# A change to a kernel

A Trainium2 kernel in raw Bass. Each change is traced through the code before it is run; then its result is given, and at the end why.

## The inputs

The reference program's inputs, by name, type and shape:

~~~text
x: float32 [3125, 64]
src: int32 [100000]
dst: int32 [100000]
edge_attr_64: float32 [100000, 64]
edge_type_16: int32 [100000]
edge_type_32: int32 [100000]
edge_weight: float32 [100000]
edge_weight1: float32 [100000, 1]
L0_gnn_W: float32 [64, 64]
L0_gnn_b: float32 [64]
L1_gnn_W: float32 [64, 64]
L1_gnn_b: float32 [64]
L1_gnn_eps: float32 []
L2_gnn_basis: float32 [30, 64, 64]
L2_gnn_coeff: float32 [32, 30]
L2_gnn_self_weight: float32 [64, 64]
L2_gnn_bias: float32 [64]
L3_gnn_weight: float32 [16, 64, 64]
~~~

## The kernel

This version passes the check below. Parts that the changes do not touch are left out, as marked.

~~~python
import concourse.bass as bass
from concourse import mybir
from contextlib import ExitStack
def gnn_stack(nc, x, src, dst, edge_attr, etype16, etype32, weight0, weight3,
              W0, b0, W1, b1, eps1, basis, coeff, self_w, b2, W3, out):
    fp32, bf16, i32, fp16 = mybir.dt.float32, mybir.dt.bfloat16, mybir.dt.int32, mybir.dt.float16
    ALU, ACT, AX = mybir.AluOpType, mybir.ActivationFunctionType, mybir.AxisListType
    P = 128
    N, D = x.shape
    E = src.shape[0]
    R2, NB = coeff.shape
    R3 = W3.shape[0]
    HALF = P // 2
    SLOTS = -(-E // P)
# ... lines 15 to 17 left out
    C = 23
    PAIRS = SLOTS // (2 * C)
    assert PAIRS * 2 * C == SLOTS
    COLS = -(-N // P)
    NPAD = COLS * P
    LASTROWS = N - (COLS - 1) * P
    G = 5
    NG = COLS // G
    GW = G * D
    HC = 2 * COLS
    HCH = COLS
    LN_EPS = 1e-5
# ... lines 30 to 38 stand in the diff
    INEXACT = dict(allow_small_or_imprecise_dtypes=True)
# ... lines 40 to 55 stand in the diff
    table0 = dram("table0", [NPAD, D])
    table1 = dram("table1", [NPAD, D])
    table2 = dram("table2", [NPAD * R2, D])
    table3 = dram("table3", [NPAD * R3, D])
# ... lines 60 to 64 left out
    def halves(vec):
# ... lines 66 to 70 left out
    with ctx:
        def sb(name, shape, dt=fp32):
            return ctx.enter_context(nc.sbuf_tensor(name, shape, dt))
        def sem(name):
            return ctx.enter_context(nc.semaphore(name))
        src_i = sb("src_i", [P, SLOTS + 2 * C], i32)
        dst_i = sb("dst_i", [P, SLOTS], i32)
        rows2 = sb("rows2", [P, SLOTS + 2 * C], i32)
        rows3 = sb("rows3", [P, SLOTS + 2 * C], i32)
        key_i = sb("key_i", [P, SLOTS], i32)
        src_lo, src_hi, dst_lo, dst_hi = (sb(n, [P, SLOTS], bf16) for n in ("src_lo", "src_hi", "dst_lo", "dst_hi"))
        edge_w = sb("edge_w", [P, SLOTS])
# ... lines 83 to 98 stand in the diff
        upper = sb("upper", [P, P])
        ones = sb("ones", [P, P])
        zero_b = sb("zero_b", [P, HALF], bf16)
        feats = sb("feats", [P, COLS, D])
        side = sb("side", [P, COLS, D])
        aggT = sb("aggT", [D, G * P])
        part_hm = sb("part_hm", [P, G, 2 * D], bf16)
# ... lines 106 to 112 stand in the diff
        tail_sum = sb("tail_sum", [P, D])
        carry_hot = sb("carry_hot", [P, NPAD])
        next_i = sb("next_i", [P, 1], i32)
        last_dst, goes_on, eps_sb, eps1p = (sb(n, [P, 1]) for n in ("last_dst", "goes_on", "eps_sb", "eps1p"))
        (deg_out, out_sqrt, out_scale, deg_in, has_in, in_clip, in_sqrt, in_scale, in_inv, col_tot, col_cum,
         end_f, end_up) = (sb(n, [P, COLS]) for n in (
# ... lines 119 to 134 left out
        rel2, rel3, self3 = ([sb(f"{n}_{part}", [P, w], bf16) for part in ("h", "m", "x")]
# ... lines 136 to 141 left out
        hot_src = [in_ytile(0, bf16), in_ytile(1, bf16),
                   ends_sum[:, :, :].rearrange("p c f -> p (c f)").bitcast(bf16).rearrange("p (c e) -> p c e", e=P)]
        ramp_src = in_ytile(2, fp16)
        psA = ctx.enter_context(nc.psum_tensor("psA", [P, 4 * BANK], fp32))
        psB = ctx.enter_context(nc.psum_tensor("psB", [P, 4 * BANK], fp32))
        keep = psB[:, 0:KF * C].rearrange("p (f t) -> p f t", t=C)
        weights = psA[:, 0:SLOTS]
        attr_ps = psA[:, 0:C * D]
# ... lines 150 to 155 stand in the diff
        tot_ps = psA[:, 2 * BANK + D:2 * BANK + D + COLS]
        carry_ps = psB[:, 0:COLS * D]
        turn_ps = psA[0:D, 2 * BANK:2 * BANK + G * P]
        turn_parts = psA[:, 2 * BANK:2 * BANK + G * P].bitcast(bf16).rearrange("p (k n) -> p k n", k=2)
        def lin_ps(q):
            return psA[:, (q % 2) * BANK:(q % 2) * BANK + GW]
        def y_ps(h):
            return psB[:, (h % 2) * 2 * BANK:(h % 2 + 1) * 2 * BANK]
        def over_cols(v, n):
            return v.unsqueeze(2).broadcast_to([P, n, D])
        def cube(t):
            return t.rearrange("p (c f) -> p c f", f=D)
# ... lines 168 to 171 left out
        s_pool = sem("ramps_made")
# ... lines 173 to 192 left out
        s_zero = sem("keep_zeroed")
# ... lines 194 to 199 stand in the diff
        s_rep = sem("nodes_replicated")
# ... lines 201 to 223 left out
        s_wparts = sem("weight_parts_ready")
        s_wt = sem("weights_multiplied")
        s_wc = sem("weights_copied")
        s_y = sem("table_product")
        s_yc = sem("table_copied")
        s_yst = [sem(f"wide_table_stored{y}") for y in range(Y)]
        s_out = sem("output_stored")
        s_go = sem("chunk_started")
        LAYER_ROWS = [src_i, src_i, rows2, rows3]
# ... lines 233 to 256 stand in the diff
        @block.sync
        def _(sp):
            sp.wait_ge(s_init, INITS)
            for n, h in enumerate(halves(src)):
                sp.dma_start(src_i[n * HALF:(n + 1) * HALF, 0:SLOTS], h).then_inc(s_src, 16)
            sp.dma_start(feats[:, 0:COLS - 1, :], by_col(x[0:(COLS - 1) * P, :])).then_inc(s_x, 16)
            sp.dma_start(feats[0:LASTROWS, COLS - 1, :], x[(COLS - 1) * P:N, :]).then_inc(s_x, 16)
            for n, h in enumerate(halves(dst)):
                sp.dma_start(dst_i[n * HALF:(n + 1) * HALF, :], h).then_inc(s_dst, 16)
            after = dst[SLOTS:SLOTS + E_HALF].rearrange("(p t) -> p t", t=SLOTS)
            sp.dma_start(next_i[0:HALF, :], after[:, 0:1], allow_slow_non_contiguous=True).then_inc(s_dst, 16)
            after = dst[HI0 + SLOTS:E].rearrange("(p t) -> p t", t=SLOTS)
            sp.dma_start(next_i[HALF:P - 1, :], after[:, 0:1], allow_slow_non_contiguous=True).then_inc(s_dst, 16)
# ... lines 270 to 277 left out
            def store_sums(layer):
# ... lines 279 to 282 left out
                def body(trip, last=False):
                    for b in range(2):
                        sp.wait_ge(s_run[b], layer * PAIRS + 1 + trip)
                        sp.dma_start(sums_pt[:, bass.ds(trip * (2 * C * D) + b * C * D, C * D)],
                                     run[b][:, :]).then_inc(s_wr[b], 16)
                        if layer == 1 and not last:
                            load_attr(b, trip * (2 * C * D) + (2 + b) * C * D)
# ... lines 290 to 295 left out
            def store_table(layer):
# ... lines 297 to 303 left out
                rel, before = WIDE[layer]
                wide = tables[layer].rearrange("(n r) f -> n (r f)", r=rel)
                for c in range(COLS):
                    sp.wait_ge(s_yc, halves_before(layer, c + 1))
                    y = (before + c) % Y
                    sp.dma_start(wide[c * P:(c + 1) * P, :], ytiles[:, y, 0:rel * D]).then_inc(s_yst[y], 16)
# ... lines 310 to 316 left out
            sp.dma_start(by_col(out[0:(COLS - 1) * P, :]), feats[:, 0:COLS - 1, :]).then_inc(s_out, 16)
            sp.dma_start(out[(COLS - 1) * P:N, :], feats[0:LASTROWS, COLS - 1, :]).then_inc(s_out, 16)
            sp.wait_ge(s_out, 32)
        @block.gpsimd
        def _(pool):
# ... lines 322 to 332 stand in the diff
            steps = [0]
# ... lines 334 to 337 left out
            def weight_parts(w, value):
                cols = value.shape[1]
                low, high = slice(0, D), slice(D, P)
                rest = run[0]
                for at in range(0, cols, 2 * BANK):
# ... lines 343 to 347 left out
                    link(nc.gpsimd.tensor_tensor(x[low], rest[low, 0:n], m[low], ALU.subtract))
# ... lines 349 to 351 left out
            weight_parts(rel3, rel3_sb[:, :])
# ... lines 353 to 360 stand in the diff
                else:
                    for y in range(Y):
                        pool.wait_ge(s_yst[y], 16 * stored(WIDE[layer][1] + COLS, y))
                def body(trip):
                    for b in range(2):
                        pool.wait_ge(s_idx[b], layer * (PAIRS + 1) + 1 + trip)
# ... lines 367 to 378 stand in the diff
                pool.wait_ge(s_endi, 1)
# ... lines 380 to 382 left out
                for c in range(COLS):
# ... lines 384 to 386 left out
                    ).then_inc(s_end[c // G], 16)
# ... lines 388 to 391 left out
        def _(act):
# ... lines 393 to 400 left out
            for h in range(2):
                half = slice(h * D, (h + 1) * D)
# ... lines 403 to 416 left out
            def spread(layer, trip, b):
                if b or not first(layer, trip):
                    act.wait_ge(s_scan[1 - b], layer * PAIRS + trip + b)
                nc.scalar.copy(keep[:, :, 1:C],
                               same[:, bass.ds(trip * (2 * C) + b * C + 1, C - 1)]
                               .unsqueeze(1).broadcast_to([P, KF, C - 1])).then_inc(s_keep, 1)
            def chunks(layer):
                act.wait_ge(s_zero, layer + 1)
                if layer in (0, 3):
                    act.wait_ge(s_w, 32 if layer == 0 else 64)
# ... lines 427 to 436 stand in the diff
                        next_chunk = (trip, 1) if b == 0 else (trip + 1, 0)
                        if b and isinstance(trip, int) and trip == PAIRS - 1:
                            next_chunk = None
                        if layer == 1:
                            if isinstance(trip, int) and trip == 0 and b == 0:
                                stage_attr(trip, b)
                                spread(layer, trip, b)
                            act.wait_ge(s_used[b], n + 1)
                            nc.scalar.activation(msgT[b][:, :, :], msgT[b][:, :, :], ACT.Relu)\
                                .then_inc(s_moved[b], 1)
                            if next_chunk:
                                stage_attr(*next_chunk)
# ... lines 449 to 458 stand in the diff
                        nc.scalar.copy(run[b][:, :].rearrange("p (t f) -> p f t", f=D),
# ... lines 460 to 466 stand in the diff
                    nc.scalar.activation(in_sqrt[:, :], in_clip[:, :], ACT.Sqrt).then_inc(s_sqrt, 1)
# ... lines 468 to 472 left out
                if layer != 1:
                    nc.scalar.copy(side[:, :, :].rearrange("p c f -> p (c f)"), carry_ps).then_inc(s_csum, 1)
                def turned(g):
                    q = layer * NG + g
                    act.wait_ge(s_xt, q - NG + 1)
                    for k, t in enumerate((hmT, hlT)):
                        nc.scalar.copy(t[:, g * G * P:(g + 1) * G * P], turn_parts[:, k, :]).then_inc(s_xT, 1)
                def table(c):
                    rel, before = WIDE[layer + 1]
# ... lines 482 to 524 left out
        def _(pe):
            def count(base, trip, b):
                pe.wait_ge(s_hot[b], 2 * (base + trip) + 2)
                for s in range(C):
                    last = nc.tensor.matmul(hist, hot_lo[b][:, :, s], hot_hi[b][:, :, s],
# ... lines 530 to 535 left out
            def pick(layer, trip, b):
                n = pick_number(layer, trip, b)
                start = isinstance(n, int) and n == 0
                def replicate(trip, b):
                    for i in range(PICKS):
                        slot = bass.ds(trip * (2 * C) + (b + 1) * C - PICKS + i, 1)
                        last = nc.tensor.transpose(node_rows[:, i, :], src_c[:, slot].broadcast_to([P, P]),
                                                   ident_h[:, :])
                    last.then_inc(s_rep, 1)
                if isinstance(trip, int) and trip == 0:
                    if not start:
                        pe.wait_ge(s_sel, PICKS * n)
                    replicate(trip, b)
                for j in range(NPP):
                    if j >= 2 or not start:
# ... lines 551 to 564 stand in the diff
                                        skip_group_check=True)
                if not start:
                    last.then_inc(s_cnt64, 1)
            def spread_degrees(n):
                pe.wait_ge(s_deg64, n)
                for h in range(2):
                    last = nc.tensor.matmul(deg_ps[h * HALF:(h + 1) * HALF, :], ident[0:HALF, 0:HALF],
                                            deg64[:, h * HCH:(h + 1) * HCH], start=True, stop=True)
                last.then_inc(s_deg, 1)
# ... lines 574 to 580 left out
            nc.tensor.transpose(psA[0:NB, BANK:BANK + R2], coeff_sb[:, :], ident[0:R2, 0:R2]).then_inc(s_wt, 1)
            PARTS = 4
            for part in range(PARTS):
                count_sources(part + 2, part + 3)
                pe.wait_ge(s_wc, 2)
                for o in range(part * D // PARTS, (part + 1) * D // PARTS):
                    last = nc.tensor.matmul(psB[0:D, o * R2:(o + 1) * R2], basis_sb[:, o:D * D:D], coeffT[:, :],
                                            start=True, stop=True)
            last.then_inc(s_wt, 1)
            count_sources(PARTS + 2, PAIRS)
# ... lines 591 to 593 left out
            pe.wait_ge(s_tparts, 1)
# ... lines 595 to 618 stand in the diff
                    last = nc.tensor.matmul(carry_ps[:, c * D:(c + 1) * D], carry_hot[:, c * P:(c + 1) * P],
                                            tail_sum[:, :], start=True, stop=True)
                last.then_inc(s_carry, 1)
                def turn_sums(g):
# ... lines 623 to 630 left out
                    for j in range(G):
                        last = nc.tensor.transpose(turn_ps[:, j * P:(j + 1) * P],
                                                   cube(agg[q % 2][:, :])[:, j, :], ident[:, :])
                    last.then_inc(s_turn, 1)
                def linear(g):
# ... lines 636 to 642 left out
                    for j in range(G):
                        out_ps = lin_ps(q)[:, j * D:(j + 1) * D]
                        if layer < 2:
# ... lines 646 to 652 stand in the diff
                    pe.wait_ge(s_parts, q - NG + 1)
                    if q > NG:
# ... lines 655 to 657 left out
                    for k, t in enumerate((part_hm, part_hl)):
                        for j in range(G):
                            last = nc.tensor.transpose(turn_parts[:, k, j * P:(j + 1) * P], t[:, j, :],
                                                       ident_b[:, :])
                    last.then_inc(s_xt, 1)
                def table(c):
                    pe.wait_ge(s_xT, 2 * (layer * NG + c // G - NG + 1))
                    rel, _ = WIDE[layer + 1]
                    w = rel2 if layer == 1 else rel3
                    for h in range(rel * D // (2 * BANK)):
                        y = halves_before(layer + 1, c) + h
                        if y >= 2:
# ... lines 670 to 676 stand in the diff
                        turn_sums(g)
                        linear(g)
# ... lines 679 to 685 left out
                pe.wait_ge(s_wparts, 1)
                for g in range(NG):
# ... lines 688 to 690 left out
                    table(c + 1)
                    linear(g + 2)
                    table(c + 2)
                    if g + 1 < NG:
                        turn_parts_of(g + 1)
# ... lines 696 to 704 stand in the diff
            steps = [0]
# ... lines 706 to 713 left out
            def split(nodes, lo, hi):
# ... lines 715 to 717 left out
                link(nc.vector.tensor_scalar(key_i[:, :], nodes, HALF.bit_length() - 1, None,
                                             ALU.logical_shift_right))
                link(nc.vector.tensor_copy(hi[:, :], key_i[:, :]))
            def hot(base, trip, b, lo, hi):
                if not (base == 0 and isinstance(trip, int) and trip == 0):
# ... lines 723 to 729 stand in the diff
            link(nc.vector.tensor_scalar(ident_b[:, :], ramp_f[:, :], part_f[:, 0:1], None, ALU.is_equal))
            link(nc.vector.tensor_copy(ident_h[:, :], ident_b[:, :]))
            nc.vector.tensor_scalar(ident[:, :], ramp_f[:, :], part_f[:, 0:1], None, ALU.is_equal).then_inc(s_const, 1)
            v.wait_ge(s_src, 32)
            split(src_i[:, 0:SLOTS], src_lo, src_hi)
            v.wait_ge(s_pool, 4)
# ... lines 736 to 745 left out
            def stage(layer, b):
                nc.vector.tensor_copy(idx[b][:, :], LAYER_ROWS[layer][:, b * C:(b + 1) * C]).then_inc(s_idx[b], 1)
# ... lines 748 to 752 left out
            for g in range(NG):
                cols = slice(g * G, (g + 1) * G)
                nc.vector.tensor_tensor(side[:, cols, :], feats[:, cols, :], over_cols(out_scale[:, cols], G),
                                        ALU.mult).then_inc(s_scaled, 1)
            def split_parts(h, m, low, value, rest):
                link(nc.vector.tensor_copy(h, value))
# ... lines 759 to 770 stand in the diff
            v.wait_ge(s_dst, 64)
            nc.vector.tensor_tensor(same[:, 1:SLOTS], dst_i[:, 1:SLOTS], dst_i[:, 0:SLOTS - 1],
                                    ALU.is_equal).then_inc(s_same, 1)
            nc.vector.memset(same[:, 0:1], 0.0).then_inc(s_same, 1)
            v.wait_ge(s_same, 2)
            nc.vector.memset(same[HALF:HALF + 1, OVERLAP:OVERLAP + 1], 0.0).then_inc(s_same, 1)
# ... lines 777 to 790 left out
            def place(layer, trip, b, j):
                n = pick_number(layer, trip, b)
                v.wait_ge(s_mul, PICKS * n + 2 * j + 2)
                at = (C - PICKS + 2 * j) * D
                nc.vector.tensor_reduce(got[b][:, at:at + 2 * D].rearrange("p (s f) -> p s f", f=D),
                                        picked(pair_number(b, j)).rearrange("p s k f -> p s f k"),
                                        AX.X, ALU.add).then_inc(s_filled, 1)
            def select(layer, trip, b, slots):
                n = pick_number(layer, trip, b)
                if slots[0] == 0:
                    v.wait_ge(s_rep, n + 1)
                for i in slots:
                    j, s = i // 2, i % 2
                    if i >= HOTS or not (isinstance(n, int) and n == 0):
                        v.wait_ge(s_mul, PICKS * n + i - HOTS + 1)
                    nc.vector.tensor_tensor(
                        hot_src[i % HOTS], node_rows[:, i, :].unsqueeze(1)
# ... lines 808 to 821 stand in the diff
                        if not first(layer, trip):
                            v.wait_ge(s_run[b], n)
                        rows = got[b][:, :].rearrange("p (t f) -> p t f", f=D)
                        msg = msgT[b][:, :, :].rearrange("p f t -> p t f")
                        if layer in (0, 3):
                            nc.vector.tensor_tensor(msg, rows, weights[:, at].unsqueeze(2).broadcast_to([P, C, D]),
                                                    ALU.mult).then_inc(s_used[b], 1)
                        elif layer == 1:
                            v.wait_ge(s_aps, 2 * trip + b + 1)
                            nc.vector.tensor_tensor(msg, rows, attr_ps.rearrange("p (t f) -> p t f", f=D),
# ... lines 832 to 840 stand in the diff
                            v.wait_ge(s_scan[1 - b], n + b)
                        nc.vector.scalar_tensor_tensor(
                            msgT[b][:, :, 0], msgT[1 - b][:, :, C - 1], same[:, bass.ds(trip * (2 * C) + b * C, 1)],
                            msgT[b][:, :, 0], ALU.mult, ALU.add).then_inc(s_mixed, 1)
# ... lines 845 to 863 stand in the diff
                v.wait_ge(s_cnt64, 2)
                nc.vector.tensor_copy(deg64[:, :], hist).then_inc(s_deg64, 1)
# ... lines 866 to 887 left out
            def sum_ends(layer, g):
                q = layer * NG + g
                cols = slice(g * G, (g + 1) * G)
# ... lines 891 to 897 left out
                add = nc.vector.tensor_tensor(a, ends, side[:, cols, :].rearrange("p c f -> p (c f)"), ALU.add)
                if layer in (0, 2):
                    link(add)
                    scale = in_scale if layer == 0 else in_inv
                    add = nc.vector.tensor_tensor(cube(a), cube(a), over_cols(scale[:, cols], G), ALU.mult)
                add.then_inc(s_agg, 1)
            def finish(layer, g):
# ... lines 905 to 933 left out
                nc.vector.tensor_tensor(f, cube(tb[:, :]), over_cols(row_inv[:, :], G), ALU.mult).then_inc(s_new, 1)
                v.wait_ge(s_new, q + 1)
            def feature_parts(layer, g):
# ... lines 937 to 939 left out
                f = feats[:, g * G:(g + 1) * G, :]
                link(split_parts(part_hm[:, :, 0:D], part_hm[:, :, D:2 * D], part_hl[:, :, D:2 * D], f,
                                 cube(ta[:, :])))
                nc.vector.tensor_copy(part_hl[:, :, 0:D], part_hm[:, :, 0:D]).then_inc(s_parts, 1)
            for layer in range(4):
# ... lines 945 to 952 stand in the diff
                    nc.vector.memset(keep[:, :, 0], 0.0).then_inc(s_zero, 1)
                if layer in (0, 2):
                    nc.vector.tensor_tensor(resid[:, :, :], feats[:, :, :],
                                            bias[layer][:, :].unsqueeze(1).broadcast_to([P, COLS, D]),
                                            ALU.add).then_inc(s_resid, 1)
                chunks(layer)
# ... lines 959 to 962 left out
                if layer == 1:
                    v.wait_ge(s_carry, 2)
                    nc.vector.scalar_tensor_tensor(
                        side[:, :, :].rearrange("p c f -> p (c f)"), feats[:, :, :].rearrange("p c f -> p (c f)"),
                        eps1p[:, 0:1], carry_ps, ALU.mult, ALU.add).then_inc(s_csum, 1)
# ... lines 968 to 978 left out
_OUTS = [((3125, 64), 'float32')]
# ... lines 980 to 997 left out
    got = tuple(r.results[0][f"out_{i}_dram"] for i in range(len(_OUTS)))
    return got[0]
~~~

## The check

Each version is built for the chip and then run in the instruction-level simulator with its race detector on. The run must end, and the outputs must be finite and agree with the reference within bounds. A version can fail by a data race, a semaphore race, a deadlock, NaN or inf, wrong values, a read of memory that it has not written, or a refusal by the build. The simulator fills memory that was never written with NaN and refuses most reads of bytes that still belong to an earlier tile. The race detector takes semaphore waits and drains, with what follows from them, as order. Queue order serves between TensorE's matmuls and transposes, except in the row-tile case below; on another engine it does not order a compute instruction's write after an earlier compute instruction's read, whatever the distance. It also counts as data races, when nothing orders them, two engines on one PSUM bank and 32-partition quadrant, reads included; two matmuls from different row tiles of one tiling mode into one bank and quadrant; and two Pool instructions in which different Q7 cores both read or both write the same 16 partitions, the cores being counted from each operand's start partition. A wait on an engine's compute instruction covers its earlier compute instructions. Most reads of SBUF or PSUM bytes last written under another tensor's name are refused, padding included.

## Change 1, to the kernel above

~~~diff
--- before.py
+++ after.py
@@ -30,9 +30,11 @@
     BANK = 512
     KF = BANK // C
     PICKS = 6
+    ALL_PICKS = [PICKS, PICKS, 2, 3]
     NPP = PICKS // 2
     CENTER = NPAD // 2
     HOTS = 3
+    REL_HOTS = {2: 2, 3: 3}
     PICKED_CHUNKS = 2 * PAIRS - 2
     PARAMS = 16 * 12
     INITS = 8
@@ -40,16 +42,13 @@
     Y = 3
     def stored(n, y):
         return (n + Y - 1 - y) // Y
-    def whole(layer, trip, b):
-        return layer > 1 or (isinstance(trip, int) and (trip, b) in ((0, 0), (PAIRS - 1, 1)))
+    def whole(trip, b):
+        return isinstance(trip, int) and (trip, b) in ((0, 0), (PAIRS - 1, 1))
     def rows_in(layer, trip, b):
-        before = sum(C * PAIRS - (PICKS * (PAIRS - 1) if l < 2 else 0) for l in range(layer))
-        if layer < 2:
-            extra = PICKS if b == 0 or whole(layer, trip, b) else 0
-            rows = (C - PICKS) * trip + (C - PICKS + extra + before)
-        else:
-            rows = C * trip + (C + before)
-        return 16 * rows
+        before = sum(C * PAIRS - ALL_PICKS[l] * (PAIRS - 1) for l in range(layer))
+        some = C - ALL_PICKS[layer]
+        extra = ALL_PICKS[layer] if b == 0 or whole(trip, b) else 0
+        return 16 * (some * trip + (some + extra + before))
     assert NG * G == COLS and COLS == 25 and PICKS % 2 == 0 and PICKS % HOTS == 0 and PICKS > HOTS and CENTER <= 2048
     def dram(name, shape):
         return nc.dram_tensor(name, shape, fp32, kind="Internal").ap()
@@ -83,16 +82,28 @@
         same = sb("same", [P, SLOTS])
         idx = [sb(f"idx{b}", [P, C], i32) for b in range(2)]
         got = [sb(f"got{b}", [P, C * D]) for b in range(2)]
-        attr = [sb(f"attr{b}", [P, C * D]) for b in range(2)]
+        attr_mem = sb("attr_mem", [P, 2 * C * D])
+        attr = [attr_mem[:, b * C * D:(b + 1) * C * D] for b in range(2)]
+        masked = attr_mem[:, 0:R2 * D].rearrange("p (r f) -> p r f", f=D)
         msgT = [sb(f"msgT{b}", [P, D, C]) for b in range(2)]
         run = [sb(f"run{b}", [P, C * D]) for b in range(2)]
-        hot_lo = [sb(f"hot_lo{b}", [P, HALF, C], bf16) for b in range(2)]
-        hot_hi = [sb(f"hot_hi{b}", [P, HC, C], bf16) for b in range(2)]
+        HIST = (HALF + HC) * C
+        hist_mem = sb("hist_mem", [P, 3 * HIST], bf16)
+        def hist_low(n):
+            return hist_mem[:, n * HIST:n * HIST + HALF * C].rearrange("p (w t) -> p w t", t=C)
+        def hist_high(n):
+            return hist_mem[:, n * HIST + HALF * C:(n + 1) * HIST].rearrange("p (w t) -> p w t", t=C)
+        hot_lo, hot_hi = [hist_low(0), hist_low(1)], [hist_high(0), hist_high(1)]
+        ramp_lo = hist_low(2)
+        ramp_hi = hist_high(2)
         src_c = sb("src_c", [P, SLOTS], fp16)
+        node_base = sb("node_base", [P, COLS], fp16)
+        pick_type_i = sb("pick_type_i", [P, 3], i32)
+        pick_type = sb("pick_type", [P, 3])
+        pick_mask = sb("pick_mask", [P, 3, R2])
+        picked_T = [sb(f"picked_T{b}", [P, 2, P], bf16) for b in range(2)]
         ident_h = sb("ident_h", [P, P], fp16)
         ramp_f = sb("ramp_f", [P, P])
-        ramp_lo = sb("ramp_lo", [P, HALF, C], bf16)
-        ramp_hi = sb("ramp_hi", [P, HC, C], bf16)
         part_f = sb("part_f", [P, 1])
         ident = sb("ident", [P, P])
         ident_b = sb("ident_b", [P, P], bf16)
@@ -106,7 +117,8 @@
         part_hl = sb("part_hl", [P, G, 2 * D], bf16)
         parts = sb("parts", [P, 2 * NPAD], bf16)
         hmT, hlT = parts[:, 0:NPAD], parts[:, NPAD:2 * NPAD]
-        table_parts = parts[:, 0:COLS * 3 * D].rearrange("p (c f) -> p c f", f=3 * D)
+        table_parts = [m[:, 0:COLS * 3 * D].rearrange("p (c f) -> p c f", f=3 * D)
+                       for m in (parts, hist_mem, hist_mem, hist_mem)]
         ends_sum = sb("ends_sum", [P, COLS, D])
         zero_row = sb("zero_row", [1, D])
         resid = sb("resid", [P, COLS, D])
@@ -150,6 +162,10 @@
         node_rows = psB[:, BANK:BANK + PICKS * P // 2].bitcast(fp16).rearrange("p (s e) -> p s e", e=P)
         def picked(at):
             return psB[:, (2 + at % 2) * BANK:(2 + at % 2) * BANK + 6 * D].rearrange("p (s k f) -> p s k f", s=2, k=3)
+        def picked_ps(at):
+            return psA[:, (2 + at % 2) * BANK:(2 + at % 2) * BANK + 2 * P].rearrange("p (k e) -> p k e", k=2)
+        def rel_ps(h):
+            return (psB[:, 2 * BANK:4 * BANK], psA[:, 0:2 * BANK])[h]
         hist = psA[0:HALF, 3 * BANK:3 * BANK + HC]
         deg_ps = psA[:, 2 * BANK + 2 * D:2 * BANK + 2 * D + HCH]
         cum_ps = psA[:, 2 * BANK:2 * BANK + COLS]
@@ -194,6 +210,15 @@
         s_wps = sem("weights_in_psum")
         s_aps = sem("attr_in_psum")
         s_relc = sem("relations_copied")
+        s_ramp = sem("source_ramp_copied")
+        s_rrep = sem("rel_nodes_replicated")
+        s_type = sem("rel_types_ready")
+        s_rsel = sem("rel_source_hots_made")
+        s_rmul = sem("rel_features_picked")
+        s_rcop = sem("rel_features_copied")
+        s_prod = sem("rel_products_made")
+        s_msk = sem("rel_products_masked")
+        s_put = sem("rel_picks_placed")
         s_rel2 = sem("relations_doubled")
         s_pv = sem("pool_steps")
         s_tparts = sem("table_parts_ready")
@@ -233,24 +258,29 @@
         WIDE = {2: (R2, 0), 3: (R3, COLS)}
         def halves_before(layer, c):
             return 2 * c if layer == 2 else 2 * COLS + c
-        def trips(eng, layer, body):
-            if layer < 2:
-                body(0)
-                with eng.Fori(1, PAIRS - 2) as trip:
-                    body(trip)
-                body(PAIRS - 2)
-                body(PAIRS - 1)
-            else:
-                with eng.Fori(0, PAIRS) as trip:
-                    body(trip)
+        def trips(eng, body):
+            body(0)
+            with eng.Fori(1, PAIRS - 2) as trip:
+                body(trip)
+            body(PAIRS - 2)
+            body(PAIRS - 1)
         def first(layer, trip):
             return layer == 0 and isinstance(trip, int) and trip == 0
-        def following(layer, trip, b):
-            if layer > 1 or (isinstance(trip, int) and trip == PAIRS - 1):
+        def following(trip, b):
+            if isinstance(trip, int) and trip == PAIRS - 1:
                 return None
             return (trip, 1) if b == 0 else (trip + 1, 0)
         def pick_number(layer, trip, b):
             return 2 * trip + (layer * PICKED_CHUNKS + b - 1)
+        def rel_slots(layer, trip, b):
+            k = ALL_PICKS[layer]
+            return 2 * k * trip + (k * (b - 1) + (layer - 2) * ALL_PICKS[2] * PICKED_CHUNKS)
+        def rel_halves(layer, trip, b):
+            k = ALL_PICKS[layer] * HALVES[layer]
+            return 2 * k * trip + (k * (b - 1) + (layer - 2) * ALL_PICKS[2] * HALVES[2] * PICKED_CHUNKS)
+        def some(count):
+            return not (isinstance(count, int) and count <= 0)
+        HALVES = {2: R2 * D // (2 * BANK), 3: R3 * D // (2 * BANK)}
         def pair_number(b, j):
             return NPP * (b + 1) + j
         block = ctx.enter_context(nc.Block())
@@ -322,11 +352,12 @@
             made = [
                 nc.gpsimd.iota(ramp_f[:, :], pattern=[[1, P]], base=0, channel_multiplier=0, **INEXACT),
                 nc.gpsimd.iota(part_f[:, :], pattern=[[0, 1]], base=0, channel_multiplier=1, **INEXACT),
-                nc.gpsimd.iota(ramp_lo[:, :, :], pattern=[[1, HALF], [0, C]], base=0, channel_multiplier=0, **INEXACT),
-                nc.gpsimd.iota(ramp_hi[:, :, :], pattern=[[1, 2], [2, HCH], [0, C]], base=0, channel_multiplier=0,
+                nc.gpsimd.iota(ramp_lo, pattern=[[1, HALF], [0, C]], base=0, channel_multiplier=0, **INEXACT),
+                nc.gpsimd.iota(ramp_hi, pattern=[[1, 2], [2, HCH], [0, C]], base=0, channel_multiplier=0,
                                **INEXACT),
                 nc.gpsimd.iota(carry_hot[:, :], pattern=[[1, NPAD]], base=0, channel_multiplier=0, **INEXACT),
                 nc.gpsimd.memset(ones[:, :], 1.0),
+                nc.gpsimd.iota(node_base[:, :], pattern=[[P, COLS]], base=-CENTER, channel_multiplier=1, **INEXACT),
             ]
             for ins in made:
                 ins.then_inc(s_pool, 1)
@@ -353,8 +384,6 @@
             pool.wait_ge(s_rel2, 16)
             weight_parts(rel2, rel2_sb)
             pool.sem_inc(s_wparts, 1)
-            nc.gpsimd.iota(ramp_src, pattern=[[P, COLS], [0, P]], base=-CENTER, channel_multiplier=1,
-                           **INEXACT).then_inc(s_pool, 1)
             def gather_edges(layer):
                 if layer < 2:
                     pool.wait_ge(s_table, 16 * NG * (layer + 1))
@@ -367,12 +396,12 @@
                         if not first(layer, trip):
                             pool.wait_ge(s_used[b], layer * PAIRS + trip)
                         pool.sem_inc(s_go, 1)
-                        for s in range(C if whole(layer, trip, b) else C - PICKS):
+                        for s in range(C if whole(trip, b) else C - ALL_PICKS[layer]):
                             nc.gpsimd.indirect_dma_start(
                                 out=got[b][:, s * D:(s + 1) * D], out_offset=None, in_=tables[layer],
                                 in_offset=bass.IndirectOffsetOnAxis(ap=idx[b][:, s:s + 1], axis=0),
                             ).then_inc(s_got[b], 16)
-                trips(pool, layer, body)
+                trips(pool, body)
             def gather_ends(layer):
                 for b in range(2):
                     pool.wait_ge(s_wr[b], 16 * PAIRS * (layer + 1))
@@ -427,10 +456,27 @@
                     if layer == 0:
                         act.wait_ge(s_wc, 2)
                     nc.scalar.copy(weights, edge_w[:, :]).then_inc(s_wps, 1)
+                if layer != 1:
+                    act.wait_ge(s_wparts, 1)
+                    act.wait_ge(s_pool, 7)
+                    if layer:
+                        for y in range(Y):
+                            act.wait_ge(s_yst[y], 16 * stored(WIDE[layer][1] + COLS, y))
+                    nc.scalar.copy(ramp_src, node_base[:, :].unsqueeze(2).broadcast_to([P, COLS, P]))\
+                        .then_inc(s_ramp, 1)
+                def copy_picked(trip, b):
+                    slots = rel_slots(layer, trip, b)
+                    halves = rel_halves(layer, trip, b)
+                    for i in range(ALL_PICKS[layer]):
+                        at = (ALL_PICKS[layer] * (b + 1) + i) % 2
+                        act.wait_ge(s_rmul, slots + i + 1)
+                        if some(halves + HALVES[layer] * (i - 1)):
+                            act.wait_ge(s_prod, halves + HALVES[layer] * (i - 1))
+                        nc.scalar.copy(picked_T[at][:, :, :], picked_ps(at)).then_inc(s_rcop, 1)
                 def stage_attr(trip, b):
                     act.wait_ge(s_attr[b], 32 * (trip + 1))
                     act.wait_ge(s_used[1 - b], layer * PAIRS + trip + b)
-                    nc.scalar.copy(attr_ps, attr[b][:, :]).then_inc(s_aps, 1)
+                    nc.scalar.copy(attr_ps, attr[b]).then_inc(s_aps, 1)
                 def body(trip):
                     n = layer * PAIRS + trip
                     for b in range(2):
@@ -449,10 +495,14 @@
                         elif layer == 2:
                             spread(layer, trip, b)
                             act.wait_ge(s_got[b], rows_in(layer, trip, b))
+                            if not whole(trip, b):
+                                act.wait_ge(s_put, rel_slots(layer, trip, b) + ALL_PICKS[layer])
                             nc.scalar.copy(msgT[b][:, :, :].rearrange("p f t -> p t f"),
                                            got[b][:, :].rearrange("p (t f) -> p t f", f=D)).then_inc(s_used[b], 1)
                         else:
                             spread(layer, trip, b)
+                        if layer > 1 and following(trip, b):
+                            copy_picked(*following(trip, b))
                         act.wait_ge(s_scan[b], n + 1)
                         if not first(layer, trip):
                             act.wait_ge(s_wr[b], n * 16)
@@ -460,7 +510,7 @@
                                        msgT[b][:, :, :]).then_inc(s_run[b], 1)
                         if layer == 1 and next_chunk:
                             spread(layer, *next_chunk)
-                trips(act, layer, body)
+                trips(act, body)
             def nodes(layer):
                 if layer == 0:
                     act.wait_ge(s_clip, 2)
@@ -551,14 +601,14 @@
                         pe.wait_ge(s_filled, NPP * n + j - 1)
                     for s in range(2):
                         i = 2 * j + s
-                        if i == PICKS - 2 and following(layer, trip, b):
+                        if i == PICKS - 2 and following(trip, b):
                             pe.wait_ge(s_sel, PICKS * (n + 1))
-                            replicate(*following(layer, trip, b))
+                            replicate(*following(trip, b))
                         pe.wait_ge(s_sel, PICKS * n + i + 1)
                         for c in range(COLS):
                             last = nc.tensor.matmul(
                                 picked(pair_number(b, j))[:, s, :, :].rearrange("p k f -> p (k f)"),
-                                hot_src[i % HOTS][:, c, :], table_parts[:, c, :], start=(c == 0), stop=(c == COLS - 1))
+                                hot_src[i % HOTS][:, c, :], table_parts[layer][:, c, :], start=(c == 0), stop=(c == COLS - 1))
                         last.then_inc(s_mul, 1)
             def bound(start):
                 last = nc.tensor.matmul(hist, zero_b[:, :], zero_b[:, 0:HC], start=start, stop=not start,
@@ -595,24 +645,56 @@
             pe.wait_ge(s_relc, 1)
             def beside_chunks(trip):
                 for b in range(2):
-                    if following(0, trip, b):
-                        pick(0, *following(0, trip, b))
+                    if following(trip, b):
+                        pick(0, *following(trip, b))
                     count(PAIRS, trip, b)
-            trips(pe, 0, beside_chunks)
+            trips(pe, beside_chunks)
             bound(False)
             spread_degrees(2)
             pe.wait_ge(s_clip, 2)
             nc.tensor.matmul(cum_ps, upper[:, :], deg_in[:, :], start=True, stop=True)
             nc.tensor.matmul(tot_ps, ones[:, :], deg_in[:, :], start=True, stop=True).then_inc(s_cum, 1)
-            def picks(trip):
-                for b in range(2):
-                    if following(1, trip, b):
-                        pick(1, *following(1, trip, b))
-            def by_parts(out_ps, c, w, cols):
-                at = slice(c * P, (c + 1) * P)
-                for n, (x_part, w_part) in enumerate(((hmT, w[0]), (hmT, w[1]), (hlT, w[2]))):
-                    last = nc.tensor.matmul(out_ps, x_part[:, at], w_part[:, cols], start=(n == 0), stop=(n == 2))
+            def by_parts(out_ps, hm, hl, w, cols):
+                for n, (x_part, w_part) in enumerate(((hm, w[0]), (hm, w[1]), (hl, w[2]))):
+                    last = nc.tensor.matmul(out_ps, x_part, w_part[:, cols], start=(n == 0), stop=(n == 2))
                 return last
+            def pick_rel(layer, trip, b):
+                K, H = ALL_PICKS[layer], HALVES[layer]
+                slots, halves = rel_slots(layer, trip, b), rel_halves(layer, trip, b)
+                w = rel2 if layer == 2 else rel3
+                if some(slots):
+                    pe.wait_ge(s_rsel, slots)
+                for i in range(K):
+                    slot = bass.ds(trip * (2 * C) + (b + 1) * C - K + i, 1)
+                    last = nc.tensor.transpose(node_rows[:, i, :], src_c[:, slot].broadcast_to([P, P]),
+                                               ident_h[:, :])
+                last.then_inc(s_rrep, 1)
+                def products(i):
+                    at = (K * (b + 1) + i) % 2
+                    pe.wait_ge(s_rcop, slots + i + 1)
+                    for h in range(H):
+                        if some(halves + H * (i - 1) + h + 1):
+                            pe.wait_ge(s_msk, halves + H * (i - 1) + h + 1)
+                        for k in range(2):
+                            col = (2 * h + k) * BANK
+                            last = by_parts(rel_ps(h)[:, k * BANK:(k + 1) * BANK], picked_T[at][:, 0, :],
+                                            picked_T[at][:, 1, :], w, slice(col, col + BANK))
+                        last.then_inc(s_prod, 1)
+                for i in range(K):
+                    at = (K * (b + 1) + i) % 2
+                    pe.wait_ge(s_rsel, slots + i + 1)
+                    if some(slots + i - 1):
+                        pe.wait_ge(s_rcop, slots + i - 1)
+                    for k in range(2):
+                        for c in range(COLS):
+                            last = nc.tensor.matmul(picked_ps(at)[:, k, :],
+                                                    table_parts[layer][:, c, k * D:(k + 2) * D],
+                                                    hot_src[i % REL_HOTS[layer]][:, c, :],
+                                                    start=(c == 0), stop=(c == COLS - 1))
+                    last.then_inc(s_rmul, 1)
+                    if i:
+                        products(i - 1)
+                products(K - 1)
             def nodes(layer):
                 pe.wait_ge(s_tail, layer + 1)
                 for c in range(COLS):
@@ -646,7 +728,8 @@
                             last = nc.tensor.matmul(out_ps, aggT[:, j * P:(j + 1) * P], wT[:, layer, :],
                                                     start=True, stop=True)
                         else:
-                            last = by_parts(out_ps, g * G + j, self3, slice(0, D))
+                            at = slice((g * G + j) * P, (g * G + j + 1) * P)
+                            last = by_parts(out_ps, hmT[:, at], hlT[:, at], self3, slice(0, D))
                     last.then_inc(s_lin, 1)
                 def turn_parts_of(g):
                     q = layer * NG + g
@@ -670,7 +753,8 @@
                             pe.wait_ge(s_yc, y - 1)
                         for k in range(2):
                             col = (2 * h + k) * BANK
-                            last = by_parts(y_ps(y)[:, k * BANK:(k + 1) * BANK], c, w, slice(col, col + BANK))
+                            last = by_parts(y_ps(y)[:, k * BANK:(k + 1) * BANK], hmT[:, c * P:(c + 1) * P],
+                                            hlT[:, c * P:(c + 1) * P], w, slice(col, col + BANK))
                         last.then_inc(s_y, 1)
                 if layer in (0, 3):
                     for g in range(NG):
@@ -696,9 +780,13 @@
                     table(c + 3)
                     table(c + 4)
             for layer in range(4):
-                if layer == 1:
-                    pe.wait_ge(s_tparts, 2)
-                    trips(pe, 1, picks)
+                if layer:
+                    pe.wait_ge(s_tparts, layer + 1)
+                    def picks(trip):
+                        for b in range(2):
+                            if following(trip, b):
+                                (pick if layer == 1 else pick_rel)(layer, *following(trip, b))
+                    trips(pe, picks)
                 nodes(layer)
         @block.vector
         def _(v):
@@ -723,7 +811,7 @@
                     v.wait_ge(s_cnt[b], base + trip)
                 at = bass.ds(trip * (2 * C) + b * C, C)
                 for t, ramp, part, w in ((hot_lo, ramp_lo, lo, HALF), (hot_hi, ramp_hi, hi, HC)):
-                    nc.vector.tensor_tensor(t[b][:, :, :], ramp[:, :, :],
+                    nc.vector.tensor_tensor(t[b], ramp,
                                             part[:, at].unsqueeze(1).broadcast_to([P, w, C]),
                                             ALU.is_equal).then_inc(s_hot[b], 1)
             v.wait_ge(s_pool, 2)
@@ -759,12 +847,12 @@
                 link(nc.vector.tensor_tensor(rest, value, h, ALU.subtract))
                 link(nc.vector.tensor_copy(m, rest))
                 return nc.vector.tensor_tensor(low, rest, m, ALU.subtract)
-            def split_table(table):
-                h, m, low = (table_parts[:, :, k * D:(k + 1) * D] for k in range(3))
+            def split_table(layer, table):
+                m, h, low = (table_parts[layer][:, :, k * D:(k + 1) * D] for k in range(3))
                 split_parts(h, m, low, table[:, :, :], resid[:, :, :]).then_inc(s_tparts, 1)
             for g in range(NG):
                 v.wait_ge(s_scaled, g + 1)
-            split_table(side)
+            split_table(0, side)
             v.wait_ge(s_relc, 1)
             nc.vector.memset(keep[:, :, 0], 0.0).then_inc(s_zero, 1)
             v.wait_ge(s_pool, 6)
@@ -808,14 +896,56 @@
                         .broadcast_to([P, COLS, P]), ramp_src, ALU.is_equal).then_inc(s_sel, 1)
                     if s == 1 and j:
                         place(layer, trip, b, j - 1)
+            def select_rel(layer, trip, b):
+                K, R = ALL_PICKS[layer], WIDE[layer][0]
+                n = pick_number(layer - 2, trip, b)
+                slots = rel_slots(layer, trip, b)
+                at = bass.ds(trip * (2 * C) + (b + 1) * C - K, K)
+                nc.vector.tensor_scalar(pick_type_i[:, 0:K], LAYER_ROWS[layer][:, at], R - 1, None,
+                                        ALU.bitwise_and).then_inc(s_type, 1)
+                v.wait_ge(s_type, 3 * n + 1)
+                nc.vector.tensor_copy(pick_type[:, 0:K], pick_type_i[:, 0:K]).then_inc(s_type, 1)
+                v.wait_ge(s_type, 3 * n + 2)
+                nc.vector.tensor_tensor(pick_mask[:, 0:K, 0:R], ramp_f[:, 0:R].unsqueeze(1).broadcast_to([P, K, R]),
+                                        pick_type[:, 0:K].unsqueeze(2).broadcast_to([P, K, R]),
+                                        ALU.is_equal).then_inc(s_type, 1)
+                v.wait_ge(s_rrep, n + 1)
+                for i in range(K):
+                    if some(slots + i - REL_HOTS[layer] + 1):
+                        v.wait_ge(s_rmul, slots + i - REL_HOTS[layer] + 1)
+                    nc.vector.tensor_tensor(
+                        hot_src[i % REL_HOTS[layer]], node_rows[:, i, :].unsqueeze(1)
+                        .broadcast_to([P, COLS, P]), ramp_src, ALU.is_equal).then_inc(s_rsel, 1)
+            def place_rel(layer, trip, b):
+                K, H, R = ALL_PICKS[layer], HALVES[layer], WIDE[layer][0]
+                slots, halves = rel_slots(layer, trip, b), rel_halves(layer, trip, b)
+                v.wait_ge(s_type, 3 * pick_number(layer - 2, trip, b) + 3)
+                for i in range(K):
+                    if some(slots + i):
+                        v.wait_ge(s_put, slots + i)
+                    for h in range(H):
+                        v.wait_ge(s_prod, halves + H * i + h + 1)
+                        half = slice(h * R // H, (h + 1) * R // H)
+                        nc.vector.tensor_tensor(masked[:, half, :], cube(rel_ps(h)),
+                                                over_cols(pick_mask[:, i, half], R // H), ALU.mult)\
+                            .then_inc(s_msk, 1)
+                    v.wait_ge(s_msk, halves + H * (i + 1))
+                    to = (C - K + i) * D
+                    nc.vector.tensor_reduce(got[b][:, to:to + D], masked[:, 0:R, :].rearrange("p r f -> p f r"),
+                                            AX.X, ALU.add).then_inc(s_put, 1)
             def chunks(layer):
                 def body(trip):
                     n = layer * PAIRS + trip
                     for b in range(2):
+                        nxt = following(trip, b)
                         at = bass.ds(trip * (2 * C) + b * C, C)
-                        if layer < 2 and isinstance(trip, int) and (trip, b) == (0, 0):
-                            select(layer, *following(layer, trip, b), range(PICKS))
-                        if not whole(layer, trip, b):
+                        if layer < 2 and nxt and whole(trip, b):
+                            select(layer, *nxt, range(PICKS))
+                        if layer > 1 and nxt and whole(trip, b):
+                            select_rel(layer, *nxt)
+                        if layer > 1 and not whole(trip, b):
+                            v.wait_ge(s_put, rel_slots(layer, trip, b) + ALL_PICKS[layer])
+                        if layer < 2 and not whole(trip, b):
                             place(layer, trip, b, NPP - 1)
                             v.wait_ge(s_filled, NPP * (pick_number(layer, trip, b) + 1))
                         v.wait_ge(s_got[b], rows_in(layer, trip, b))
@@ -832,9 +962,11 @@
                                                     ALU.add).then_inc(s_used[b], 1)
                         nc.vector.tensor_copy(idx[b][:, :], LAYER_ROWS[layer][
                             :, bass.ds(trip * (2 * C) + (2 + b) * C, C)]).then_inc(s_idx[b], 1)
+                        if layer > 1 and nxt and not whole(trip, b):
+                            select_rel(layer, *nxt)
                         v.wait_ge(s_used[b], n + 1)
-                        if following(layer, trip, b) and not whole(layer, trip, b):
-                            select(layer, *following(layer, trip, b), range(1, PICKS))
+                        if layer < 2 and nxt and not whole(trip, b):
+                            select(layer, *nxt, range(1, PICKS))
                         if layer == 1:
                             v.wait_ge(s_moved[b], trip + 1)
                         if b or not first(layer, trip):
@@ -845,19 +977,21 @@
                         v.wait_ge(s_mixed, 2 * n + b + 1)
                         v.wait_ge(s_keep, 2 * n + b + 1)
                         for f in range(0, D, KF):
-                            some = msgT[b][:, f:min(f + KF, D), :].rearrange("p f t -> p (f t)")
+                            block_of = msgT[b][:, f:min(f + KF, D), :].rearrange("p f t -> p (f t)")
                             last = nc.vector.tensor_tensor_scan(
-                                some, keep[:, 0:min(KF, D - f), :].rearrange("p f t -> p (f t)"), some,
+                                block_of, keep[:, 0:min(KF, D - f), :].rearrange("p f t -> p (f t)"), block_of,
                                 0.0, ALU.mult, ALU.add)
                         last.then_inc(s_scan[b], 1)
                         if layer == 0:
                             hot(PAIRS, trip, b, dst_lo, dst_hi)
-                        if following(layer, trip, b) and following(layer, *following(layer, trip, b)):
-                            select(layer, *following(layer, *following(layer, trip, b)), [0])
+                        if layer < 2 and nxt and following(*nxt):
+                            select(layer, *following(*nxt), [0])
+                        if layer > 1 and nxt:
+                            place_rel(layer, *nxt)
                 if layer in (0, 3):
                     v.wait_ge(s_wps, 1 if layer == 0 else 2)
-                v.wait_ge(s_pool, 7)
-                trips(v, layer, body)
+                v.wait_ge(s_ramp, max(layer, 1))
+                trips(v, body)
                 v.wait_ge(s_scan[1], (layer + 1) * PAIRS)
                 nc.vector.tensor_copy(tail_sum[:, :], msgT[1][:, :, C - 1]).then_inc(s_tail, 1)
             def degrees():
@@ -945,8 +1079,8 @@
                 if layer:
                     stage(layer, 0)
                     stage(layer, 1)
-                if layer == 1:
-                    split_table(feats)
+                if layer:
+                    split_table(layer, feats)
                 if layer:
                     if layer > 1:
                         v.wait_ge(s_yc, halves_before(layer, COLS))
~~~

### Trace

1. Inventory in diff order.
- Constants: `ALL_PICKS = [6, 6, 2, 3]`, `REL_HOTS`, and new `whole` and `rows_in`.
- SBUF: `attr_mem` holds `attr` and `masked`. `hist_mem` holds the hots, the ramps and `table_parts[1..3]`. New tensors are `node_base`, `pick_type_i`, `pick_type`, `pick_mask` and `picked_T`.
- PSUM: `picked_ps` uses psA banks 2 and 3. `rel_ps(0)` uses psB banks 2 and 3, and `rel_ps(1)` uses psA banks 0 and 1.
- Nine semaphores are added; `trips` peels first and last trips on all layers.
- Pool: `node_base` iota added, `ramp_src` iota removed, fewer gathers in layers 2 and 3.
- ACT: writes `ramp_src`; adds `copy_picked` and the `s_put` wait.
- PE: adds `pick_rel`; `by_parts` takes operands; layers 2 and 3 run picks before `nodes`.
- DVE: the part order becomes m, h, low; `select_rel` and `place_rel` are added; `split_table` runs on every layer from 1.

2. Is the row count right? In layer 2 each full chunk gathers 23 rows and a picked one 21. For b=0, trip 0: 21·0+21+2 = 23. For b=0, trip 1: 21+23 = 44 = 23+21. For b=1, trip 0: 21. For b=1, last trip T: 21T+23. The b=0 value at T is also 21T+23. `before` uses 23·PAIRS − k(PAIRS−1), one full chunk per parity. This agrees with `range(C if whole(trip, b) else C - ALL_PICKS[layer])`.

3. Do views fit? HIST = (64+50)·23 = 2622, so `hist_mem` has 7866 elements. The table parts take 25·192 = 4800, below the ramps at 5244. `halves_before` gives two halves per column in layer 2 and one in layer 3, so R2 = 32 and R3 = 16. `masked` takes 2048 of 2944 floats. The ramps are last needed in layer 0.

4. Does the swapped part order break the product? `table_parts[layer][:, c, k * D:(k + 2) * D]` gives [m; h] for k=0 and [h; low] for k=1. `hmT` is [h; m] and `hlT` is [h; low]. The printed `weight_parts` line puts the residual of the weights into `x[low]`, which meets h in the second operand. That needs h first, and k=1 has it. In the first operand each half must meet the same weight part for the swap to be harmless; the lines that fill `w[0]` and `w[1]` are partly left out. For layers 0 and 1, `place` sums all three parts, so order does not matter.

5. Are the slot counters right? First pick (0,1) of layer 2: `rel_slots` = 2·(0)+0 = 0. Chunk (1,0): 4−2 = 2. Layer 3 starts at 2·PICKED_CHUNKS. For `hot_src`, layer 2 slot 2 waits `s_rmul` ≥ 1, the earlier user of entry 0. Layer 3, i=1 waits slots−1, which within layer 3 is the earlier user of entry 1. `picked_ps` slot n waits `s_rcop` ≥ n−1, the read of slot n−2. `rel_ps` half q of layer 2 waits `s_msk` ≥ q−1 (H=2): halves+2(i−1)+h+1 is the previous slot's same half. `picked_T` waits `s_prod` for products of slot n−2. `masked` is rewritten after `s_put` ≥ slots+i. These close.

6. Do the chunk waits form a cycle? DVE in chunk (0,0) of layer 2 does `select_rel(0,1)`, then its own scan, then `place_rel(0,1)`. ACT spreads, copies the message, then `copy_picked(0,1)`, then waits `s_scan`. PE needs only `s_rsel` and `s_rcop`. ACT reaches `copy_picked` before the scan wait, after `s_keep`, so DVE's scan is not blocked. No cycle.

7. Is `ramp_src` safe? Its bytes are the third wide tile. ACT waits all `s_yst[y]` to `stored(...+COLS, y)` before writing, and DVE waits `s_ramp` at `max(layer, 1)`: 1, 1, 2, 3, matching ACT's increments in layers 0, 2 and 3. Through it DVE's writes into wide tiles 0 and 1 are ordered too. Each view fits: 6400 bytes in 8192.

8. Which PSUM banks do the first new PE instructions of layers 2 and 3 touch? `node_rows` is at `psB[:, BANK:...]`, bank 1. `y_ps(h)` with even h is psB banks 0 and 1. Formerly PE in layer 2 went straight to `nodes`, whose first wait is `s_tail`. Now `pick_rel` begins with transposes into bank 1. What orders those after the copies out of `y_ps`?

9. Layer 1 `nodes` ends with `table(24)`, halves y = 48 and 49. The only wait on copies is `pe.wait_ge(s_yc, y - 1)`: for y=49 that is 48, so copies 0 to 47 are done. Half 48 occupies banks 0 and 1, and its copy is the 49th. Then PE does `pe.wait_ge(s_tparts, 3)`. In `pick_rel` slots = 0, so no `s_rsel` wait. The transposes follow.

10. Does `s_tparts` ≥ 3 imply copy 48? DVE at the top of layer 2 does `stage`, `stage`, `split_table(2, feats)` and only then `v.wait_ge(s_yc, halves_before(layer, COLS))`. The increment stands before the wait. DVE's last printed link to PE in layer 1 is `s_parts` for g=4, which PE needs before `table(20)` to `table(24)`. DVE can thus finish the split while PE is in the tables. The loop's DVE tail is left out, but nothing printed there waits for `s_yc`.

11. Layer 3: `halves_before(3, 24)` = 74, one half. PE waits `s_yc` ≥ 73, multiplies half 74 into banks 0 and 1, waits `s_tparts` ≥ 4, then `s_rsel` ≥ 2·PICKED_CHUNKS, reached in layer 2. The transposes overwrite bank 1 with half 74 uncopied. DVE again increments `s_tparts` before its `s_yc` wait of 75. ACT copies through `s_yc`; its exact lines are left out, but it must read half 74 after `s_y`, which PE has only just signalled. The Trainium skill says two engines on one bank and quadrant together collide, and a semaphore guard is needed.

12. Other new regions: `hist_mem` at layer 1 is rewritten after `v.wait_ge(s_cnt64, 2)`, which covers the counts. Later rewrites follow `s_prod` waits. `picked_ps` in psA bank 2 follows `s_xT`, which PE waits in `table`. `rel_ps(0)` in layer 2 covers half 49's banks 2 and 3, but products wait `s_rcop`, after ACT's own copies. `attr_mem` follows `s_aps`.

13. Weighing: counters, views and arithmetic close. The transposes into `node_rows` at the starts of layers 2 and 3 have no printed order after the copies of halves 48 and 74 in psB bank 1. The same fault could spoil table values, but the race detector should meet it first. The remaining doubt is the omitted DVE and ACT lines. Forecast: a data race on psB bank 1.

Verdict before the run: it fails with a data race (chance of passing: 17 in 100).

### Result

The version failed with a data race.

~~~text
PsumBankConflict: PSUM bank conflict (core 0): Activation READ(psB) and the earlier PE WRITE(psB) both use PSUM bank 5, partitions 0-31, and nothing orders them: the earlier instruction is PE instruction #12127 and engine Activation is only synchronized with PE instructions through #12119.
Prior Instruction I-7103 :  PE Matmult out=[dt.float16@psB_set+1152:[[4096, 128], [1, 128]]] in=[dt.float16@ident_h_set:[[128, 128], [1, 128]], dt.float16@src_c_set+45:[[782, 128], [0, 128]]] start_tensor_calc=True stop_tensor_calc=True is_transpose=True tile_size=(128, 128) tile_position=(0, 0)  update:S[rel_nodes_replicated]++1
Current Instruction I-3138 : ACT TensorCopy wait:S[table_product]>=49 out=[dt.float32@ytiles_set:[[6144, 128], [1, 1024]]] in=[dt.float32@psB_set:[[2048, 128], [1, 1024]]]  update:S[table_copied]++1
~~~

## Trying a fix

Step 9 found it: at `psB_set+1152`, PE #12127 writes the second `node_rows` slot in bank 5, half 48's second bank. Activation's copy, waiting `table_product` ≥ 49, knows PE through #12119. Step 11 finds the same in layer 3. PE needs `s_yc` 50 and 75 before its picks.

~~~diff
--- before.py
+++ after.py
@@ -783,4 +783,6 @@
                 if layer:
                     pe.wait_ge(s_tparts, layer + 1)
+                    if layer > 1:
+                        pe.wait_ge(s_yc, halves_before(layer, COLS))
                     def picks(trip):
                         for b in range(2):
~~~

The wait puts every table copy of the previous layer before the first transpose, and before the products in psB banks 2 and 3. Its counts, 50 and 75, are those on which DVE already waits, and PE has signalled all the products by then, so no cycle arises. The remaining risk is a second fault later in layers 2 or 3, or wrong values if the left-out weight parts do not suit the swapped operand; the printed counters close. Chance of passing: 83 in 100.

The patched version failed with a data race.

~~~text
RaceCondition: Single-core race (core 0)
WRITE(resid) without proper synchronization with prior op READ(resid) which is DVE instruction #1336, but this WRITE is only synchronized with DVE instructions through #1335.
Prior Instruction I-10750 : DVE TensorTensor wait:S[vector_steps]>=144 out=[dt.bfloat16@hist_mem_set+128:[[7866, 128], [192, 25], [1, 64]]] in=[dt.float32@resid_set:[[1600, 128], [1, 1600]], dt.bfloat16@hist_mem_set:[[7866, 128], [192, 25], [1, 64]]] op=AluOpType.subtract  update:S[table_parts_ready]++1
Current Instruction I-10753 : DVE TensorTensor out=[dt.float32@resid_set:[[1600, 128], [1, 1600]]] in=[dt.float32@feats_set:[[1600, 128], [1, 1600]], dt.float32@bias2_set:[[64, 128], [0, 25], [1, 64]]] op=AluOpType.add  update:S[residual_ready]++1
~~~

### A second try, on top of the first

The bank conflict is gone; it hid a second fault, again at the start of layer 2. The prior op, DVE #1336, is the last subtract of `split_parts`, called by `split_table(2, feats)`. It reads `resid` as the remainder and signals `table_parts_ready`. Its own wait, `vector_steps` ≥ 144, covers only earlier steps, and DVE then knows itself through #1335. The residual add, with `bias2`, overwrites `resid` without waiting for that read, and queue order does not serve on DVE. The change set this off with `split_table(layer, feats)` under `if layer:`; formerly the split ran in layer 1, which has no residual add. The add needs `s_tparts` at `layer + 1`: 3 in layer 2. Layer 0 gets the same guard, 1. Layer 3 writes no residual, so the wait belongs in the residual branch.

~~~diff
--- before.py
+++ after.py
@@ -1089,4 +1089,5 @@
                     nc.vector.memset(keep[:, :, 0], 0.0).then_inc(s_zero, 1)
                 if layer in (0, 2):
+                    v.wait_ge(s_tparts, layer + 1)
                     nc.vector.tensor_tensor(resid[:, :, :], feats[:, :, :],
                                             bias[layer][:, :].unsqueeze(1).broadcast_to([P, COLS, D]),
~~~

Each split adds one to `s_tparts`, so 1 and 3 have been issued by DVE itself before the waits, and no deadlock can arise. The wait covers #1336 and everything before it. The scratch of `pick_type`, `pick_mask` and `masked` already has waits after its reads, and the layer 3 split likely follows `s_new`. What remains is a fault in the picked chunks of layers 2 and 3, which have not yet been seen to run, or wrong values from left-out weight parts. Chance of passing: 80 in 100.

The patched version passed the check.

The runs confirm both faults: the bank conflict was gone after the first patch, and the `resid` race after the second; nothing was run on a chip. The two patches together cure them. PE gives up starting its layer 2 and 3 picks beside the last table copies. The layer 0 guard was not needed, since earlier runs passed that add, and no run tested the layer 3 wait alone. The layer 3 `s_new` remark is a guess.

## Why change 1 failed

The deciding rule is in the Trainium skill's page on PSUM: two engines on one bank and quadrant need a semaphore between them. Before the change, PE entered layer 2 at `pe.wait_ge(s_tail, layer + 1)`, which DVE raises after its `s_yc` wait.

The second fault has the check's own rule: on DVE, queue order does not put a write after an earlier read.

A chip could be harmed by the first fault: where the two accesses overlap in time, the skill page reports a collision error and wrong read data, and the transposes can also overwrite uncopied table values.

The trace in hindsight. The forecast was right, by the true cause. Steps 8 to 10 decided it. The first result settles the open doubt about the left-out DVE lines for layer 2.

Step 11's twin in layer 3 was not reached in the failing version; the same code order makes it likely, and the patched version closes it with the same wait.

Step 12 is false at "Later rewrites follow `s_prod` waits". The rewrite of `hist_mem` for layer 2 follows the `s_mul` waits in `place`, since layer 1 uses `pick`; only layer 3's follows `s_prod`.

Step 4 left the weight parts open, resting on left-out lines; the pass shows that the swapped order keeps the values within bounds. Step 11 inferred the details of ACT's copies.

Step 6 is false at "PE needs only `s_rsel` and `s_rcop`". `products` also waits on `s_msk`, in layer 2 already for slot 1 of chunk (0,1), and DVE raises that in `place_rel` after its scan. There is still no cycle, because PE has raised `s_rmul` for every slot of the chunk before it waits for a mask of that chunk, so ACT can finish `copy_picked`.

Steps 12 and 13 also missed `resid`, so the transposes were not the only open race.

To carry over. When work is added before a phase's first wait and reuses a double-buffered PSUM bank, count the copies that the last iteration's waits guarantee, and check whether the semaphore gating the new work is raised before or after the producer's own wait for those copies. When a helper is called at a new place, check its scratch tensor too: the next write of it needs a wait or an explicit drain that covers the helper's last read, even on the same engine.
